# A change to a kernel

A Trainium2 kernel in Tile. Each change is traced through the code before it is run; then its result is given, and at the end why.

## The inputs

From the reference program:

~~~python
kernel_name = 'mk_gnn_ffn_d1_gnn_r8_8d9202'
~~~

The reference program's inputs, by name, type and shape:

~~~text
x: float32 [6250, 256]
src: int32 [206250]
dst: int32 [206250]
L0_gnn_W: float32 [256, 256]
L0_gnn_b: float32 [256]
L0_gnn_prelu_a: float32 [256]
L0_ffn_Wr: float32 [256, 8]
L0_ffn_br: float32 [8]
L0_ffn_W1: float32 [8, 256, 512]
L0_ffn_b1: float32 [8, 512]
L0_ffn_W2: float32 [8, 512, 256]
L0_ffn_b2: float32 [8, 256]
L0_ffn_gamma: float32 [256]
L0_ffn_beta: float32 [256]
~~~

## The kernel

This version passes the check below. Parts that the changes do not touch are left out, as marked.

~~~python
import itertools
import math
from contextlib import ExitStack
import concourse.bass as bass
import concourse.tile as tile
from concourse import mybir
from concourse.bass import ds
from concourse.masks import make_identity
from concourse._compat import with_exitstack
F32 = mybir.dt.float32
BF16 = mybir.dt.bfloat16
F32R = mybir.dt.float32r
F16 = mybir.dt.float16
I32 = mybir.dt.int32
I16 = mybir.dt.int16
AF = mybir.ActivationFunctionType
OP = mybir.AluOpType
AX = mybir.AxisListType
# ... lines 19 to 21 left out
P = 128
FAR = 16383
LN_EPS = 1e-5
# ... lines 25 to 29 left out
def gnn_moe_kernel(
    ctx: ExitStack,
    tc: tile.TileContext,
    x: bass.AP,
    src: bass.AP,
    dst: bass.AP,
    gnn_w: bass.AP,
    gnn_b: bass.AP,
    prelu_a: bass.AP,
    wr: bass.AP,
    br: bass.AP,
    w1: bass.AP,
    b1: bass.AP,
    w2: bass.AP,
    b2: bass.AP,
    gamma: bass.AP,
    beta: bass.AP,
    out: bass.AP,
):
    nc = tc.nc
    N, D = x.shape
    (E,) = src.shape
    NE, _, FF = w1.shape
    NT = -(-N // P)
    ND = D // P
    NF = FF // P
    NCH = -(-E // P)
    NSB = -(-NCH // P)
    NPAD = NT * P
    NC = -(-NPAD // (2 * P))
    NPR = NC * P
    PK = 2 * NT
# ... lines 62 to 74 stand in the diff
    GE = GC * P
    NQ = 14
    NGT = (NT - 4) * QT // (NQ + QT)
    NDT = NT - NGT
    G0 = NDT - 1 - -(-NGT * NQ // QT)
    GM = -(-GC // NQ)
    assert E >= GE and NQ > QT and G0 >= 2
    const = ctx.enter_context(tc.tile_pool(name="const", bufs=1))
    big = ctx.enter_context(tc.tile_pool(name="big", bufs=1))
    main = ExitStack()
    wide = main.enter_context(tc.tile_pool(name="wide", bufs=1))
    ap = main.enter_context(tc.tile_pool(name="ap", bufs=1))
    slots = main.enter_context(tc.tile_pool(name="slots", bufs=1))
    op2 = main.enter_context(tc.tile_pool(name="oh", bufs=2))
    dram = ctx.enter_context(tc.tile_pool(name="dram", bufs=1, space=bass.MemoryType.DRAM))
    def rows_of(i):
        return min(P, N - i * P)
    def node_rows(i):
        r = rows_of(i)
        return [(0, i * P, r)] + ([(r, 0, P - r)] if r < P else [])
    def bcast_row(pool, v, name, eng):
        t = pool.tile([P, v.shape[0]], F32, name=name)
# ... lines 97 to 109 stand in the diff
    bad_i = big.tile([P, 1], I32, name="bad_i")
    mean2 = big.tile([P, NT], F32, name="mean2")
# ... lines 112 to 118 stand in the diff
    g_first = big.tile([P, NGT], F32, name="g_first")
    g_at = big.tile([P, NGT], I32, name="g_at")
    x1_d = dram.tile([NPAD, D], F32, name="x1_d")
    hp2 = [None] * NB_T
    pk_d = dram.tile([NSB * P * P, 2], F32, name="pk_d")
    ident_r = const.tile([P, P], F32R, name="ident_r")
    ident = ident_r.bitcast(F32)
    ident_b = const.tile([P, P], BF16, name="ident_b")
    iota_f = const.tile([P, P], F32, name="iota_f")
    ones = const.tile([P, P], F32, name="ones")
    acc = const.tile([P, D], F32, name="acc")
    back = const.tile([P, NE], F32, name="back")
    iota2 = wide.tile([P, P, 2], BF16, name="iota2")
    keyT = wide.tile([P, NPR], BF16, name="keyT")
    loT = wide.tile([P, NPR], BF16, name="loT")
    early = ap.tile([P, NT * P], F32, name="early", tag="a1")
    room = [0]
    def in_early(words, dtype):
        room[0] += words
        return early[:, room[0] - words : room[0]].bitcast(dtype)
    hk = []
    def h_room(i):
# ... lines 141 to 149 stand in the diff
    with ExitStack() as ph:
        ep = ph.enter_context(tc.tile_pool(name="ep", bufs=1))
        wp = ph.enter_context(tc.tile_pool(name="wp", bufs=1))
        xt_ = ph.enter_context(tc.tile_pool(name="xt_", bufs=2))
        ps_t = ph.enter_context(tc.tile_pool(name="ps_t", bufs=2, space=bass.MemoryType.PSUM))
        ps_h = ph.enter_context(tc.tile_pool(name="ps_h", bufs=2, space=bass.MemoryType.PSUM))
        ps_k = ph.enter_context(tc.tile_pool(name="ps_k", bufs=1, space=bass.MemoryType.PSUM))
        ps_c = ph.enter_context(tc.tile_pool(name="ps_c", bufs=1, space=bass.MemoryType.PSUM))
        fullb = E // (P * P)
        rest = E - fullb * P * P
        rrows, rcols = rest // P, rest % P
        edges = slots.tile([P, 2, NSB, P], I32, name="edges", tag="s1")
        def load_edges(t, v, pad, eng):
# ... lines 163 to 174 left out
            if rcols:
                eng.dma_start(
                    out=t[rrows : rrows + 1, fullb, :rcols],
                    in_=v[E - rcols : E].rearrange("(o e) -> o e", o=1),
                )
            return t
        xbs, x_two = {}, [None]
        def x_load(i):
            if i % 2 == 0:
                x_two[0] = slots.tile([P, 2, TB, D], F32, name="xb", tag=f"s{2 + i // 2}")
            xb = x_two[0][:, i % 2]
            full = min(TB, N // P - i * TB)
            r0 = i * TB * P
            nc.sync.dma_start(
                out=xb[:, :full, :],
                in_=x[r0 : r0 + full * P, :].rearrange("(t p) d -> p t d", p=P),
            )
            for t in range(full, TB):
# ... lines 193 to 203 stand in the diff
        nc.gpsimd.iota(g_i, pattern=[[1, NW], [NW, P]], base=0, channel_multiplier=0)
        g_h = in_early(NG // 2, F16)
        nc.vector.tensor_copy(g_h, g_i)
        mean_m = ep.tile([P, P], F32, name="mean_m")
        nc.vector.memset(mean_m, 1.0 / D)
        ones_b = ep.tile([P, 1], BF16, name="ones_b")
# ... lines 210 to 217 stand in the diff
        nc.gpsimd.memset(acc, 0.0)
        nc.gpsimd.memset(mean2[:, NT - 1 :], 0.0)
        nc.gpsimd.memset(rstd2[:, NT - 1 :], 0.0)
        gi = ep.tile([P, 2 * NGT + 1], I32, name="gi")
# ... lines 222 to 233 stand in the diff
        g_before = ep.tile([P, NGT], F32, name="g_before")
        nc.vector.tensor_scalar(g_before, gi[:, NGT : 2 * NGT], float(NDT), None, op0=OP.is_lt)
        g_part = ep.tile([P, 1], F32, name="g_part")
        nc.vector.tensor_copy(g_part, gi[:, 2 * NGT :])
# ... lines 238 to 254 stand in the diff
        w_c = w_sb
        for k in range(ND):
            nc.vector.tensor_tensor(w_c[:, k, :], w_sb[:, k, :], pw[:, 0], OP.subtract)
        pcnt = ps_c.tile([P, P], F32, name="pcnt")
        s_f = ep.tile([P, NSB], F32, name="s_f")
        cmps = [in_early(NG // 2, BF16) for _ in range(2)]
        nc.vector.tensor_scalar(
            s_f, dst_r[:, :, 0], 0.5, 1.0 / (2 * WP), op0=OP.add, op1=OP.mult
        )
        for b in range(NSB):
            cmp_ = cmps[b % 2]
            nc.vector.tensor_scalar(cmp_, g_h, s_f[:, b : b + 1], None, op0=OP.is_gt)
            for w in range(NW):
                nc.tensor.matmul(
# ... lines 269 to 277 stand in the diff
        pk = slots.tile([P, NSB, P, 2], F32, name="pk", tag="s0")
        hi_i = pk.bitcast(I32)[:, :, :, 1]
        pk_at = pk_d.rearrange("(b p e) f -> p b (e f)", p=P, e=P)
        for b in (slice(0, NSB // 2), slice(NSB // 2, NSB)):
            nc.vector.tensor_scalar(
                hi_i[:, b, :], src_r[:, b, :], 7, None, op0=OP.arith_shift_right
            )
            nc.vector.scalar_tensor_tensor(
                pk[:, b, :, 0], dst_r[:, b, :], float(NT), hi_i[:, b, :], op0=OP.mult, op1=OP.add
            )
            nc.vector.scalar_tensor_tensor(
                pk[:, b, :, 1], hi_i[:, b, :], float(-P), src_r[:, b, :],
                op0=OP.mult, op1=OP.add,
            )
            nc.sync.dma_start(
# ... lines 293 to 299 stand in the diff
        def h_step(m, between):
            if m < NH:
                nt = min(2, NT - 2 * m)
                pt = ps_t.tile([P, 2, ND, P], F32, name="pt")
                for t in range(nt):
                    i, at = divmod(2 * m + t, TB)
                    for k in range(ND):
                        nc.tensor.transpose(
                            pt[:, t, k, :], xbs[i][:, at, k * P : (k + 1) * P], ident
                        )
                xT = xt_.tile([P, 2, ND, P], F32, name="xT")
                nc.scalar.copy(xT[:, :nt], pt[:, :nt])
                turned[m] = nt, xT
            between()
            if m > 0:
                nt, xT = turned.pop(m - 1)
                p = ps_h.tile([P, 2, D], F32, name="p")
                for t in range(nt):
                    for k in range(ND):
                        nc.tensor.matmul(
# ... lines 320 to 326 stand in the diff
                h_step(m, between)
                n -= 1
            return n == 0
        st = ep.tile([P, NT, 6], F32, name="st")
# ... lines 331 to 337 stand in the diff
        wins, runs = {}, {}
        for w in range(NW):
            wins[w] = in_early(WE, I32)
            nc.gpsimd.indirect_dma_start(
# ... lines 342 to 371 stand in the diff
            if u * HG >= NDT * P // 2:
                return
            s = slice(u * HG, (u + 1) * HG)
            pair = []
            at, room_ = 0, unit().bitcast(BF16)
            for v, m in ((loT, P), (keyT, PK)):
                oh = room_[:, at : at + HG * m].rearrange("p (q m t) -> p q m t", m=m, t=2)
                at += HG * m
                nc.vector.tensor_tensor(
                    oh,
                    iota2[:, :m, :].unsqueeze(1).to_broadcast([P, HG // 2, m, 2]),
                    v[:, s].rearrange("p (q t) -> p q t", t=2).unsqueeze(2)
                    .to_broadcast([P, HG // 2, m, 2]),
                    OP.is_equal,
# ... lines 386 to 392 stand in the diff
            s = slice(w * WP, (w + 1) * WP)
            nc.vector.tensor_tensor(
                key, runs[w][:, :, :, 0], q_n[:, s].unsqueeze(2).to_broadcast([P, WP, P]),
                OP.subtract,
            )
        def turn_keys(w):
            key = kts.pop(w)
            s = slice(w * WP, (w + 1) * WP)
            lo = runs[w].rearrange("p j e f -> p j (e f)").bitcast(BF16)
            lo = lo.rearrange("p j (e f) -> p j e f", f=4)
            pks = [ps_k.tile([P, WP, P], BF16, name=f"pk{i}") for i in range(2)]
            for j in range(WP):
                nc.tensor.transpose(pks[0][:, j, :], key[:, j, :], ident_b)
            for j in range(WP):
                nc.tensor.transpose(pks[1][:, j, :], lo[:, j, :, 3], ident_b)
            for v, pk_ in ((keyT, pks[0]), (loT, pks[1])):
                nc.scalar.copy(
# ... lines 410 to 428 stand in the diff
        search(2)
# ... lines 430 to 502 stand in the diff
        br_bc = bcast_row(const, br, "br_bc", nc.sync)
        wr_sb = const.tile([P, ND, NE], F32, name="wr_sb")
        nc.sync.dma_start(out=wr_sb, in_=wr.rearrange("(k p) e -> p k e", p=P))
        np_ = main.enter_context(tc.tile_pool(name="np", bufs=3))
        sp_ = main.enter_context(tc.tile_pool(name="sp", bufs=2))
        gp = main.enter_context(tc.tile_pool(name="gp", bufs=6))
        og = main.enter_context(tc.tile_pool(name="og", bufs=2))
        ps_g = main.enter_context(tc.tile_pool(name="ps_g", bufs=1, space=bass.MemoryType.PSUM))
        ps_a = main.enter_context(tc.tile_pool(name="ps_a", bufs=4, space=bass.MemoryType.PSUM))
        ps_o = main.enter_context(tc.tile_pool(name="ps_o", bufs=3, space=bass.MemoryType.PSUM))
        BG = 4
        NBG = P // 2 // BG
        NHG = P // 2 // HG
        NBH = HG // BG
        tiles, pouts, xs, x1s = {}, {}, {}, {}
        def counts(n, b):
            if n >= NDT:
# ... lines 520 to 523 left out
            for i in range(BG):
                w = n * (P // 2) + b * BG + i
                oh_lo, oh_key = ohs[w // HG]
                q, t = divmod(w % HG, 2)
# ... lines 528 to 531 left out
            nc.scalar.copy(
# ... lines 533 to 535 left out
        def own(n):
            a = tiles[n][:, n, :]
            nc.vector.tensor_tensor(a, a.bitcast(F32), ident, OP.add)
        def sums(n, h0, h1):
            if h0 == 0:
                pouts[n] = ps_o.tile([P, 2, D], F32, name="po")
            for h in range(h0, h1):
                g = (n + 1 + h) % NT
                nc.tensor.matmul(
                    pouts[n].rearrange("p k d -> p (k d)"), tiles[n][:, g, :],
                    hp2[g // TB][:, g % TB].rearrange("p k d -> p (k d)"),
                    start=(h == 0), stop=(h == NT - 1),
                )
# ... lines 549 to 552 left out
        def node(n):
            x1 = sp_.tile([P, D], F32, name="x1")
            x1s[n] = x1
            nc.scalar.copy(x1, pouts[n][:, 0, :])
            nc.vector.tensor_tensor(x1, x1, pouts[n][:, 1, :], OP.add)
            nc.vector.scalar_tensor_tensor(
                x1, x1, dinv[:, n : n + 1], b_bc, op0=OP.mult, op1=OP.add
            )
            low = sp_.tile([P, D], F32, name="low")
            nc.vector.scalar_tensor_tensor(low, x1, 0.0, a_bc, op0=OP.min, op1=OP.mult)
            nc.vector.scalar_tensor_tensor(x1, x1, 0.0, low, op0=OP.max, op1=OP.add)
            nc.vector.tensor_tensor(x1, x1, xs.pop(n), OP.add)
            nc.sync.dma_start(out=x1_d[n * P : (n + 1) * P, :], in_=x1)
        def stat(n):
            x1 = x1s.pop(n)
            st = np_.tile([P, 6], F32, name="st2")
            mv = np_.tile([P, 2], F32, name="mv2")
            nc.vector.bn_stats(st, x1)
            nc.vector.bn_aggr(mv, st)
            r = rows_of(n)
            nc.vector.tensor_copy(mean2[:r, n : n + 1], mv[:r, 0:1])
            rs = rstd2[:, n : n + 1]
            nc.vector.tensor_scalar(rs[:r], mv[:r, 1:2], LN_EPS, None, op0=OP.add)
            nc.scalar.activation(rs[:r], rs[:r], AF.Sqrt)
            nc.vector.reciprocal(rs[:r], rs[:r])
            nc.vector.scalar_tensor_tensor(
                acc[:r], x1[:r], rs[:r], acc[:r], op0=OP.mult, op1=OP.add
            )
        def g_edges(g):
            if g >= NGT:
                return
            for v, t in ((src, g_src), (dst, g_dst)):
                nc.gpsimd.indirect_dma_start(
                    out=t[:, g, :], out_offset=None, in_=v.rearrange("(e o) -> e o", o=1),
                    in_offset=bass.IndirectOffsetOnAxis(ap=g_at[:, g : g + 1], axis=0),
                )
        def g_less(g):
            if g >= NGT:
                return
            nc.vector.scalar_tensor_tensor(
# ... lines 593 to 624 stand in the diff
                if j < NGT * GC:
                    g_rows[j] = gp.tile([P, 2 * D], F32R, name="rows")
                    nc.gpsimd.indirect_dma_start(
                        out=g_rows[j], out_offset=None, in_=hl_d,
                        in_offset=bass.IndirectOffsetOnAxis(
                            ap=g_src[:, j // GC, j % GC : j % GC + 1], axis=0
                        ),
                    )
        def g_chunks(q):
            g, r = divmod(q, NQ)
            return g, range(r * GC // NQ, (r + 1) * GC // NQ) if 0 <= g < NGT else ()
        def g_hot(q):
# ... lines 637 to 640 left out
            for i, c in enumerate(chunks):
                nc.scalar.activation(oh[:, i, :], iota_f, AF.Abs, bias=g_neg[:, g, c : c + 1])
            oh = oh[:, : len(chunks), :]
            nc.scalar.activation(oh, oh.bitcast(F32), AF.Relu, scale=-1.0, bias=1.0)
        def g_sums(q):
# ... lines 646 to 648 left out
            n = NDT + g
            if chunks[0] == 0:
                pouts[n] = ps_g.tile([P, 2, D], F32, name="pg")
                nc.tensor.matmul(
                    pouts[n].rearrange("p k d -> p (k d)"), ident_r,
                    hp2[n // TB][:, n % TB].rearrange("p k d -> p (k d)"),
# ... lines 655 to 657 left out
            for i, c in enumerate(chunks):
                nc.tensor.matmul(
                    pouts[n].rearrange("p k d -> p (k d)"), oh[:, i, :],
                    g_rows.pop(g * GC + c), start=False, stop=(c == GC - 1),
                )
# ... lines 663 to 704 stand in the diff
                q = (n - G0) * NHG + c
                g_hot(q)
                one_hots((n + 1) * NHG + c + 1)
                for b in range(NBH):
                    counts(n + 1, c * NBH + b)
                sums(n, c * NT // NHG, (c + 1) * NT // NHG)
                done, since = divmod(q, NQ)
                done += NDT - 1
                if since == 0 and NDT <= done < NT:
                    node(done)
                if c == 1 and n > 0:
                    node(n - 1)
                    if n + 2 < NDT:
# ... lines 718 to 720 left out
                if since == 2 and NDT <= done < NT:
                    stat(done)
                if since == NQ - QT and NDT - 1 <= done < NT - 1:
                    load(done + 1, "xg")
                if c == 3 and n > 0:
                    stat(n - 1)
                g_sums(q)
                if since == 1 and q > 0:
# ... lines 729 to 739 stand in the diff
            stat(done)
        stat(NDT - 1)
        order.close()
    TN = 4
# ... lines 744 to 746 left out
    late = ctx.enter_context(tc.tile_pool(name="late", bufs=1))
    hp = ctx.enter_context(tc.tile_pool(name="hp", bufs=2))
    xp = ctx.enter_context(tc.tile_pool(name="xp", bufs=AH + 3))
# ... lines 750 to 758 left out
    def take(i):
        yt = xp.tile([P, TN, D], F32, name="yt")
        xt = xp.tile([P, TN, D], F32, name="xt")
        xT = hp.tile([P, ND, TN * P], F32, name="xT2", bufs=AH + 1)
        ahead[i] = yt, xT, xt
        fill(i)
    def fill(i):
        t0, nt = groups[i]
        nc.sync.dma_start(
            out=ahead[i][2][:, :nt, :],
            in_=x1_d[t0 * P : (t0 + nt) * P, :].rearrange("(t p) d -> p t d", p=P),
        )
    def turn(i, ps_x, eng):
        t0, nt = groups[i]
        yt, xT, xt = ahead[i]
        px = ps_x.tile([P, ND, TN, P], F32, name="px")
        for t in range(nt):
# ... lines 776 to 784 left out
    def biases(i):
        _, nt = groups[i]
# ... lines 787 to 793 left out
    with ExitStack() as ph:
# ... lines 795 to 801 left out
        def route(rp, ps_r, beside, turns):
            junk = rp.tile([P, NT], F32, name="junk")
# ... lines 804 to 845 left out
            first = [col("i0"), col("i1")]
# ... lines 847 to 884 left out
        def otherwise():
            bad = nc.values_load(bad_i[0:1, 0:1], min_val=0, max_val=1)
            with tc.For_i(0, bad), ExitStack() as ph:
                fp = ph.enter_context(tc.tile_pool(name="fp", bufs=1))
                ps_f = ph.enter_context(tc.tile_pool(name="ps_f", bufs=1, space=bass.MemoryType.PSUM))
                NCF = E // P
                left = E - NCF * P
                NTF = N // P
# ... lines 893 to 912 left out
                def degrees(c):
                    d_i = of_chunk(dst, c, FAR, "d_i")
                    h_i = fp.tile([P, 1], I32, name="h_i")
                    nc.vector.tensor_scalar(h_i, d_i, 7, None, op0=OP.arith_shift_right)
                    l_i = fp.tile([P, 1], I32, name="l_i")
                    nc.vector.tensor_scalar(l_i, d_i, P - 1, None, op0=OP.bitwise_and)
                    hl_f = fp.tile([P, 2], F32, name="hl_f")
                    nc.vector.tensor_copy(hl_f[:, 0:1], h_i)
                    nc.vector.tensor_copy(hl_f[:, 1:2], l_i)
                    oh_h = fp.tile([P, NT], F32, name="oh_h")
                    nc.vector.tensor_scalar(oh_h, iota_f[:, :NT], hl_f[:, 0:1], None, op0=OP.is_equal)
                    oh_l = fp.tile([P, P], F32, name="oh_l")
                    nc.vector.tensor_scalar(oh_l, iota_f, hl_f[:, 1:2], None, op0=OP.is_equal)
                    pd = ps_f.tile([P, D], F32, name="pg")[:, :NT]
                    nc.tensor.matmul(pd, oh_l, oh_h, start=True, stop=True)
                    nc.vector.tensor_tensor(deg_f, deg_f, pd, OP.add)
# ... lines 929 to 937 left out
                def layernorm_of(v, mean, rstd):
                    st = fp.tile([P, 6], F32, name="st_o")
# ... lines 940 to 954 left out
                def scaled_h(t):
# ... lines 956 to 960 left out
                    pt = ps_f.tile([P, ND, P], F32, name="pt_o")
# ... lines 962 to 972 left out
                    at = total[:, NTF, :] if t is None else (
# ... lines 974 to 980 left out
                def messages(c):
# ... lines 982 to 984 left out
                    nc.gpsimd.indirect_dma_start(
                        out=g_f, out_offset=None, in_=hs_d,
                        in_offset=bass.IndirectOffsetOnAxis(ap=s_i2, axis=0),
# ... lines 988 to 990 left out
                    with tc.For_i(0, NT) as t:
# ... lines 992 to 996 left out
                        at = total[:, ds(t, 1), :].rearrange("p o d -> p (o d)")
                        nc.vector.tensor_tensor(at, at, pg, OP.add)
                def first_out(t):
                    at = total[:, NTF, :] if t is None else (
# ... lines 1001 to 1007 left out
                    lo = fp.tile([P, D], F32, name="lo_o")
# ... lines 1009 to 1040 left out
        with ExitStack() as once:
            rp = once.enter_context(tc.tile_pool(name="rp", bufs=1))
            ps_r = once.enter_context(
                tc.tile_pool(name="ps_r", bufs=1, space=bass.MemoryType.PSUM)
# ... lines 1045 to 1071 left out
    with ExitStack() as ph:
        op_ = ph.enter_context(tc.tile_pool(name="op", bufs=3))
# ... lines 1074 to 1077 left out
        def layer_1(i):
            t0, nt = groups[i]
# ... lines 1080 to 1093 left out
        def layer_2(i):
            t0, nt = groups[i]
            yt, _, xt = ahead.pop(i)
            hT = hTs.pop(i)
            st = op_.tile([P, TN, 6], F32, name="st3")
            mv = op_.tile([P, TN, 2], F32, name="mv3")
            rs = op_.tile([P, TN], F32, name="rs3")
# ... lines 1101 to 1162 left out
~~~

## The check

Each version is built for the chip and then run in the instruction-level simulator with its race detector on. The run must end, and the outputs must be finite and agree with the reference within bounds. A version can fail by a data race, a semaphore race, a deadlock, NaN or inf, wrong values, a read of memory that it has not written, or a refusal by the build. The simulator fills memory that was never written with NaN and refuses most reads of bytes that still belong to an earlier tile. Tile gives a tile its slot at its first write; tiles of one tag take their slots in the order in which the code first writes them, while other ready work may be reordered; a deadlock over slots is found when the kernel is built.

## Change 1, to the kernel above

~~~diff
--- before.py
+++ after.py
@@ -62,13 +62,15 @@
     TB = 7
     WP = 5
     WE = 512
-    mu = 2.0 * E / N
+    mu = 1.0 * E / N
+    WD = 2 * WP
     spans = [
-        (max(0, int(j * mu - 6 * math.sqrt(j * mu))),
-         min(WE, P + int(j * mu + 6 * math.sqrt(j * mu)))) for j in range(WP)
+        (max(0, int(k * mu - 6 * math.sqrt(k * mu))),
+         min(WE, P + int(k * mu + 6 * math.sqrt(k * mu)))) for k in range(WD)
     ]
-    whole = [(0, WE)] * WP
+    whole = [(0, WE)] * WD
     assert NT % TB == 0 and D == 2 * P and N % 2 == 0 and PK <= P and E >= WE and NC % WP == 0
+    assert N % (2 * NC) == 0
     NB_T = NT // TB
     QT = 4
     GC = 36
@@ -97,13 +99,17 @@
         eng.dma_start(out=t, in_=v.partition_broadcast(P))
         return t
     NW = NC // WP
-    WA = 3
+    WA = 5
     HG = 16
     def unit():
         return op2.tile([P, HG * (P + PK) // 2], F32, name="unit")
-    assert HG * (P + PK) // 2 >= WP * P * 2
+    assert HG * (P + PK) // 2 >= WP * P * 2 <= TB * D and NB_T % 2 == 1
     HK = NT // 2
-    assert NT == 2 * HK + 1
+    RAW = 30
+    SQ = 4
+    SL = -(-(E - 1) // (SQ * P))
+    SLOT = [1, 2, 3, 5, 6, 0, 4]
+    assert NT == 2 * HK + 1 and HK < RAW <= NT and SL < 2 * D
     dinv = big.tile([P, NT], F32, name="dinv")
     rs = big.tile([P, NT], F32, name="rs")
     sc = big.tile([P, NT], F32, name="sc")
@@ -112,7 +118,14 @@
     rstd2 = big.tile([P, NT], F32, name="rstd2")
     hs_d = dram.tile([NPAD, D], F32, name="hs_d")
     hl_d = dram.tile([NPAD, 2 * D], F32, name="hl_d")
-    tot = big.tile([P, 4], F32, name="tot")
+    tot = big.tile([P, SQ + 2], F32, name="tot")
+    lb = big.tile([P, 2 * NC + 1], F32, name="lb")
+    lo_s = big.tile([P, NW, WD], F32, name="lo_s")
+    hi_s = big.tile([P, NW, WD], F32, name="hi_s")
+    st_f = big.tile([P, NW], F32, name="st_f")
+    real = big.tile([P, 1], F32, name="real")
+    so_i = big.tile([P, SQ], I32, name="so_i")
+    deg_d = dram.tile([P, 2 * NC], F32, name="deg_d")
     g_src = big.tile([P, NGT, GC], I32, name="g_src")
     g_dst = big.tile([P, NGT, GC], I32, name="g_dst")
     g_neg = g_dst.bitcast(F32)
@@ -141,9 +154,8 @@
         t = ap.tile([P, NT * P], F32, name="hk", tag=f"a{i}")
         hk.append((i * HK, HK, t[:, : HK * D].rearrange("p (t d) -> p t d", d=D)))
     h_room(0)
-    hk2 = wide.tile([P, 1, D], F32, name="hk2")
     def h_at(n, m=1):
-        i = min(n // HK, 2)
+        i = n // HK
         return hk[i][2][:, n - i * HK : n - i * HK + m, :]
     order = ExitStack()
     order.enter_context(tc.manual_schedule(engines={PE, DVE, ACT, SP, POOL}))
@@ -193,11 +205,13 @@
                 for p0, r0, r in node_rows(i * TB + t):
                     nc.sync.dma_start(out=xb[p0 : p0 + r, t, :], in_=x[r0 : r0 + r, :])
             xbs[i] = xb
+            if i == NB_T - 1:
+                xbs[NB_T] = x_two[0][:, 1].rearrange("p t d -> p (t d)")
         w_sb = ep.tile([P, ND, D], F32, name="w_sb")
         nc.scalar.dma_start(out=w_sb, in_=gnn_w.rearrange("(k p) n -> p k n", p=P))
         dst_r = load_edges(edges[:, 0], dst, FAR, nc.sync)
         src_r = load_edges(edges[:, 1], src, 0, nc.scalar)
-        for i in range(2):
+        for i in range(3):
             x_load(i)
         NG = NW * P
         g_i = in_early(NG, I32)
@@ -210,8 +224,8 @@
         nc.vector.memset(ones_b, 1.0)
         ident_0 = ep.tile([P, P], F32, name="ident_0")
         make_identity(nc, ident_0)
-        q_i = ep.tile([P, NC], I32, name="q_i")
-        nc.gpsimd.iota(q_i, pattern=[[2, NC]], base=0, channel_multiplier=2 * NC)
+        q_i = ep.tile([P, 2 * NC + 1], I32, name="q_i")
+        nc.gpsimd.iota(q_i, pattern=[[1, 2 * NC + 1]], base=0, channel_multiplier=2 * NC)
         iota_i = in_early(2 * P, I32).rearrange("p (i t) -> p i t", t=2)
         nc.gpsimd.iota(iota_i, pattern=[[1, P], [0, 2]], base=0, channel_multiplier=0)
         nc.gpsimd.memset(ones, 1.0)
@@ -222,12 +236,16 @@
         nc.gpsimd.iota(gi[:, :NGT], pattern=[[P, NGT]], base=NDT * P, channel_multiplier=0)
         nc.gpsimd.iota(gi[:, NGT : 2 * NGT], pattern=[[-1, NGT]], base=0, channel_multiplier=1)
         nc.gpsimd.iota(gi[:, 2 * NGT :], pattern=[[0, 1]], base=0, channel_multiplier=GC)
-        q_f = ep.tile([P, NC], F32, name="q_f")
+        q_f = ep.tile([P, 2 * NC + 1], F32, name="q_f")
         nc.vector.tensor_copy(q_f, q_i)
-        q_a = ep.tile([P, NC], F32, name="q_a")
+        q_a = ep.tile([P, 2 * NC + 1], F32, name="q_a")
         nc.vector.tensor_scalar(q_a, q_f, -1.0, 0.5, op0=OP.mult, op1=OP.add)
         q_n = ep.tile([P, NC], F32, name="q_n")
-        nc.vector.tensor_scalar(q_n, q_f, float(NT), None, op0=OP.mult)
+        nc.vector.tensor_scalar(
+            q_n, q_f[:, : 2 * NC].rearrange("p (c t) -> p c t", t=2)[:, :, 0], float(NT), None,
+            op0=OP.mult,
+        )
+        nc.vector.tensor_scalar(real, q_f[:, 0:1], float(N), None, op0=OP.is_lt)
         nc.vector.tensor_copy(ident_r, ident_0)
         nc.vector.tensor_copy(ident_b, ident_0)
         nc.vector.tensor_copy(g_first, gi[:, :NGT])
@@ -238,17 +256,13 @@
         nc.vector.tensor_copy(iota_f, iota_i[:, :, 0])
         nc.vector.tensor_copy(iota2, iota_i)
         nc.vector.tensor_scalar(back, iota_f[:, :NE], float(NE), None, op0=OP.subtract)
-        base = ep.tile([P, NW, WP], F32, name="base")
-        for j in range(WP):
-            for wa, wz, (e0, e1) in ((0, NW - 1, spans[j]), (NW - 1, NW, whole[j])):
-                nc.gpsimd.memset(
-                    base[:, wa:wz, j], e0 + (e1 - e0) / 2.0 if j < WA else float(e0)
-                )
-        none = ep.tile([P, NC], F32, name="none")
-        nc.vector.tensor_scalar(none, q_f, float(N), float(WE), op0=OP.is_ge, op1=OP.mult)
-        nc.vector.tensor_tensor(
-            base, base, none.rearrange("p (w j) -> p w j", j=WP), OP.add
-        )
+        base = ep.tile([P, NW, WD], F32, name="base")
+        for k, (e0, e1) in enumerate(spans):
+            nc.gpsimd.memset(
+                base[:, : NW - 1, k], e0 + (e1 - e0) / 2.0 if k < WA else float(e0)
+            )
+        nc.gpsimd.memset(base[:, NW - 1, :WA], WE / 2.0)
+        nc.gpsimd.memset(base[:, NW - 1, WA:], 0.0)
         pw = ps_h.tile([P, 2, D], F32, name="p")
         for k in range(ND):
             nc.tensor.matmul(pw[:, 0], mean_m, w_sb[:, k, :], start=(k == 0), stop=(k == ND - 1))
@@ -269,9 +283,8 @@
                     pcnt[:, w : w + 1], cmp_[:, w * P : (w + 1) * P], ones_b,
                     start=(b == 0 and w == 0), stop=(b == NSB - 1), skip_group_check=True,
                 )
-        st_f = ep.tile([P, NW], F32, name="st_f")
         st_i = ep.tile([P, NW], I32, name="st_i")
-        st_a = ep.tile([P, NW, WP], F32, name="st_a")
+        st_a = ep.tile([P, NW, WD], F32, name="st_a")
         nc.vector.tensor_scalar(st_f, pcnt[:, :NW], 1.0, 0.0, op0=OP.subtract, op1=OP.max)
         nc.vector.tensor_scalar(st_f, st_f, float(P), float(E - WE), op0=OP.mult, op1=OP.min)
         nc.vector.tensor_copy(st_i, st_f)
@@ -293,7 +306,7 @@
                 out=pk_at[:, b, :], in_=pk[:, b].rearrange("p b e f -> p b (e f)")
             )
         nc.vector.tensor_tensor(
-            st_a, st_f.unsqueeze(2).to_broadcast([P, NW, WP]), base, OP.add
+            st_a, st_f.unsqueeze(2).to_broadcast([P, NW, WD]), base, OP.add
         )
         turned = {}
         NH = -(-NT // 2)
@@ -320,7 +333,12 @@
                             p[:, t], xT[:, t, k, :], w_c[:, k, :],
                             start=(k == 0), stop=(k == ND - 1),
                         )
-                nc.scalar.copy(h_at(2 * (m - 1), nt), p[:, :nt])
+                n = 2 * (m - 1)
+                if n < RAW:
+                    nc.scalar.copy(h_at(n, nt), p[:, :nt])
+                else:
+                    for t in range(nt):
+                        parts(n + t, p[:, t])
         steps = iter(range(NH + 1))
         def h_some(n, between=lambda: None):
             for m in itertools.islice(steps, n):
@@ -331,7 +349,7 @@
         def x_stats(i):
             for t in range(TB):
                 nc.vector.bn_stats(st[:, i * TB + t, :], xbs[i][:, t, :])
-        r_f = ep.tile([P, NC], F32, name="r_f")
+        r_f = ep.tile([P, 2 * NC + 1], F32, name="r_f")
         r_i = ep.tile([P, NC], I32, name="r_i")
         junk = in_early(WE // 2, BF16)
         junk_a = in_early(WE // 2, BF16)
@@ -342,30 +360,47 @@
                 out=wins[w], out_offset=None, in_=dst.rearrange("(e o) -> e o", o=1),
                 in_offset=bass.IndirectOffsetOnAxis(ap=st_i[:, w : w + 1], axis=0),
             )
+        for k, (e0, e1) in enumerate(spans):
+            nc.gpsimd.memset(lo_s[:, : NW - 1, k], float(e0) if e0 > 0 else -1.0)
+            nc.gpsimd.memset(hi_s[:, : NW - 1, k], float(e1))
+        nc.gpsimd.memset(lo_s[:, NW - 1, :], -1.0)
+        nc.gpsimd.memset(hi_s[:, NW - 1, :], float(WE))
+        nc.gpsimd.memset(tot, 0.0)
+        nc.gpsimd.iota(so_i, pattern=[[SL, SQ]], base=0, channel_multiplier=SQ * SL)
+        def below(w, c, e0, e1):
+            nc.vector.tensor_scalar(
+                junk[:, e0:e1], wins[w][:, e0:e1], q_f[:, c : c + 1], 0.0,
+                op0=OP.is_lt, op1=OP.add, accum_out=r_f[:, c : c + 1],
+            )
         def search(w):
-            c0 = w * WP
-            for j, (e0, e1) in enumerate(spans if w < NW - 1 else whole):
-                c = c0 + j
-                if j < WA:
+            c0 = w * WD
+            for k, (e0, e1) in enumerate(spans if w < NW - 1 else whole):
+                c = c0 + k
+                if k < WA:
                     nc.scalar.activation(
                         junk_a[:, e0:e1], wins[w][:, e0:e1], AF.Sign, bias=q_a[:, c : c + 1],
                         accum_out=r_f[:, c : c + 1],
                     )
                 else:
-                    nc.vector.tensor_scalar(
-                        junk[:, e0:e1], wins[w][:, e0:e1], q_f[:, c : c + 1], 0.0,
-                        op0=OP.is_lt, op1=OP.add, accum_out=r_f[:, c : c + 1],
-                    )
-            for j0, j1, by in ((WA, WP, 1.0), (0, WA, -0.5)):
+                    below(w, c, e0, e1)
+            if w == NW - 1:
+                below(w, c0 + WD, 0, WE)
+            for k0, k1, by in ((WA, WD, 1.0), (0, WA, -0.5)):
                 nc.vector.scalar_tensor_tensor(
-                    r_i[:, c0 + j0 : c0 + j1], r_f[:, c0 + j0 : c0 + j1], by, st_a[:, w, j0:j1],
+                    lb[:, c0 + k0 : c0 + k1], r_f[:, c0 + k0 : c0 + k1], by, st_a[:, w, k0:k1],
                     op0=OP.mult, op1=OP.add,
                 )
-            runs[w] = unit()[:, : WP * P * 2].rearrange("p (j e f) -> p j e f", j=WP, f=2)
-            for j in itertools.chain(range(WA, WP), range(WA)):
+            nc.vector.tensor_copy(
+                r_i[:, w * WP : (w + 1) * WP],
+                lb[:, c0 : c0 + WD].rearrange("p (j t) -> p j t", t=2)[:, :, 0],
+            )
+            at = xbs[NB_T - 1 + 1] if w == 2 else unit()
+            runs[w] = at[:, : WP * P * 2].rearrange("p (j e f) -> p j e f", j=WP, f=2)
+            for j in range(WP):
+                c = w * WP + j
                 nc.gpsimd.indirect_dma_start(
                     out=runs[w][:, j].rearrange("p e f -> p (e f)"), out_offset=None, in_=pk_d,
-                    in_offset=bass.IndirectOffsetOnAxis(ap=r_i[:, c0 + j : c0 + j + 1], axis=0),
+                    in_offset=bass.IndirectOffsetOnAxis(ap=r_i[:, c : c + 1], axis=0),
                 )
         ohs = {}
         def one_hots(u):
@@ -386,7 +421,6 @@
                 )
                 pair.append(oh)
             ohs[u] = pair
-        ev = slots.tile([P, NPR, 2], BF16, name="ev", tag=f"s{NB_T - 1}")
         kts = {}
         def keys(w):
             key = kts[w] = wp.tile([P, WP, P], BF16, name="key")
@@ -410,19 +444,62 @@
                     v.rearrange("s (p c) -> s p c", c=NC)[:, :, s],
                     pk_.rearrange("s c p -> s p c"),
                 )
-        def key_hots(w):
-            s = slice(w * WP, (w + 1) * WP)
-            k = keyT.rearrange("s (p c) -> s p c", c=NC)[:, :, s]
-            e = ev.rearrange("s (p c) j -> s p c j", c=NC)[:, :, s, :]
-            nc.vector.tensor_scalar(e[:, :, :, 0], k, float(NT), None, op0=OP.is_lt)
+        for i in range(3, NB_T):
+            x_load(i)
+        dm = ep.tile([P, NT], F32, name="dm")
+        va = ep.tile([P, NT], F32, name="va")
+        def x_rstd():
+            nc.vector.tensor_tensor(dm, st[:, :, 1], st[:, :, 4], OP.subtract)
+            nc.vector.tensor_tensor(va, st[:, :, 2], st[:, :, 5], OP.add)
+            nc.vector.scalar_tensor_tensor(dm, dm, 0.25, dm, op0=OP.mult, op1=OP.mult)
+            nc.vector.scalar_tensor_tensor(va, va, 1.0 / D, dm, op0=OP.mult, op1=OP.add)
+            nc.vector.tensor_scalar(va, va, LN_EPS, None, op0=OP.add)
+            nc.scalar.activation(rs, va, AF.Sqrt)
+            nc.vector.reciprocal(rs, rs)
+        deg = ep.tile([P, 2 * NC], F32, name="deg")
+        deg_r = ep.tile([NT, P], F32, name="deg_r")
+        def degrees():
+            nc.vector.tensor_tensor(deg, lb[:, 1:], lb[:, : 2 * NC], OP.subtract)
+            nc.vector.tensor_scalar(deg, deg, 0.0, real, op0=OP.max, op1=OP.mult)
+            nc.sync.dma_start(out=deg_d, in_=deg)
+            nc.sync.dma_start(
+                out=deg_r,
+                in_=deg_d.rearrange("p k -> (p k)")[:NPAD].rearrange("(t i) -> t i", i=P),
+            )
+        def scales():
+            pdeg = pcnt[:, NW : NW + NT]
+            nc.tensor.transpose(pdeg, deg_r, ident[:NT, :NT])
+            nc.scalar.activation(dinv, pdeg, AF.Sqrt, bias=1.0)
+            nc.vector.reciprocal(dinv, dinv)
+            nc.vector.tensor_tensor(sc, rs, dinv, OP.mult)
+        left = [min(TB, NT - i * TB) for i in range(NB_T)]
+        def parts(n, h):
+            i, t = divmod(n, TB)
+            if hp2[i] is None:
+                hp2[i] = slots.tile([P, TB, 2, D], F32R, name=f"hp{i}", tag=f"s{SLOT[i]}")
+            s = sc[:, n : n + 1]
+            hi, lo = (hp2[i][:, t, k, :] for k in range(2))
+            nc.scalar.activation(hi, h, AF.Copy, scale=s)
             nc.vector.scalar_tensor_tensor(
-                e[:, :, :, 1], k, float(2 * NT), e[:, :, :, 0], op0=OP.is_lt, op1=OP.subtract
-            )
-        for i in range(2, NB_T):
-            x_load(i)
+                lo, h, s, hi.bitcast(F32), op0=OP.mult, op1=OP.subtract
+            )
+            left[i] -= 1
+            if left[i] == 0:
+                nc.sync.dma_start(
+                    out=hl_d[i * TB * P : (i + 1) * TB * P, :]
+                    .rearrange("(t p) d -> p t d", p=P),
+                    in_=hp2[i].rearrange("p t k d -> p t (k d)").bitcast(F32),
+                )
+        kept = iter(range(RAW))
+        def kept_parts(k):
+            for n in itertools.islice(kept, k):
+                parts(n, h_at(n)[:, 0, :])
+        def turned_keys(w):
+            keys(w)
+            turn_keys(w)
         h_some(2)
         search(0)
-        h_some(2)
+        h_some(1)
         search(1)
         x_stats(0)
         h_some(2)
@@ -430,73 +507,55 @@
         x_stats(1)
         h_some(2)
         search(3)
+        x_stats(2)
+        h_some(2)
+        search(4)
+        degrees()
+        h_room(1)
+        x_stats(3)
+        turned_keys(0)
+        h_some(2)
+        x_stats(4)
+        turned_keys(1)
+        h_some(2)
+        x_stats(5)
         h_some(1)
-        search(4)
-        x_stats(2)
-        h_room(1)
-        hk.append((2 * HK, 1, hk2))
-        h_some(2)
-        dm = ep.tile([P, NT], F32, name="dm")
-        va = ep.tile([P, NT], F32, name="va")
-        for w in range(NW):
-            keys(w)
-            turn_keys(w)
-            if w + 3 < NB_T:
-                x_stats(w + 3)
-            if w + 4 == NB_T:
-                nc.vector.tensor_tensor(dm, st[:, :, 1], st[:, :, 4], OP.subtract)
-                nc.vector.tensor_tensor(va, st[:, :, 2], st[:, :, 5], OP.add)
-                nc.vector.scalar_tensor_tensor(dm, dm, 0.25, dm, op0=OP.mult, op1=OP.mult)
-                nc.vector.scalar_tensor_tensor(va, va, 1.0 / D, dm, op0=OP.mult, op1=OP.add)
-                nc.vector.tensor_scalar(va, va, LN_EPS, None, op0=OP.add)
-                nc.scalar.activation(rs, va, AF.Sqrt)
-            if w + 1 == NW:
-                nc.vector.reciprocal(rs, rs)
-            h_some(2 if w + 1 < NW else 1)
-            key_hots(w)
-        pdeg = pcnt[:, NW : NW + NT]
-        for n in range(NT):
-            nc.tensor.matmul(
-                pdeg[:, n : n + 1],
-                ev[:, n * P // 2 : (n + 1) * P // 2, :].rearrange("s i j -> s (i j)"), ones_b,
-                start=True, stop=True, skip_group_check=True,
-            )
-        deg = ep.tile([P, NT], F32, name="deg")
-        nc.vector.tensor_scalar(deg, pdeg, 1.0, None, op0=OP.add)
-        nc.scalar.activation(dinv, deg, AF.Sqrt)
-        nc.vector.reciprocal(dinv, dinv)
-        nc.vector.tensor_tensor(sc, rs, dinv, OP.mult)
-        def parts(n):
-            i, t = divmod(n, TB)
-            if t == 0:
-                hp2[i] = slots.tile([P, TB, 2, D], F32R, name=f"hp{i}", tag=f"s{i}")
-            h = h_at(n)[:, 0, :]
-            s = sc[:, n : n + 1]
-            hi, lo = (hp2[i][:, t, k, :] for k in range(2))
-            nc.scalar.activation(hi, h, AF.Copy, scale=s)
-            nc.vector.scalar_tensor_tensor(
-                lo, h, s, hi.bitcast(F32), op0=OP.mult, op1=OP.subtract
-            )
-        ns = iter(range(NT))
-        def some_parts(k):
-            for n in itertools.islice(ns, k):
-                parts(n)
-        made = 0
-        while h_some(1, lambda: some_parts(3)):
+        turned_keys(2)
+        x_stats(6)
+        h_some(1)
+        x_rstd()
+        h_some(1)
+        scales()
+        made = RAW // 2
+        while h_some(1, lambda: kept_parts(2)):
             made += 1
-            if made in (3, 5):
-                one_hots(made // 4)
+            if made == RAW // 2 + 2:
+                turned_keys(3)
+            if made == RAW // 2 + 4:
+                turned_keys(4)
+            if made in (RAW // 2 + 5, RAW // 2 + 7):
+                one_hots((made - RAW // 2 - 5) // 2)
+        kept_parts(21 - 2 * (NH + 1 - RAW // 2 - 1))
+        in_tile = ep.tile([NT, 1], F32, name="in_tile")
+        nc.vector.tensor_reduce(in_tile, deg_r, AX.X, OP.add)
+        many = ep.tile([NT, 2], F32, name="many")
+        nc.vector.tensor_scalar(
+            many[:, 0:1], g_before[:NT, 0:1], -1.0, 1.0, op0=OP.mult, op1=OP.add
+        )
+        nc.vector.scalar_tensor_tensor(
+            tot[:NT, SQ + 1 : SQ + 2], in_tile, float(GE), many[:, 0:1],
+            op0=OP.is_gt, op1=OP.mult,
+        )
+        g_sum = ep.tile([NT, NGT], F32, name="g_sum")
+        nc.vector.tensor_scalar(g_sum, g_before[:NT], in_tile, None, op0=OP.mult)
         pto = ps_h.tile([P, 2, D], F32, name="p")
-        nc.tensor.matmul(pto[:NT, 0, :P], deg, ones, start=True, stop=True)
-        tto = ep.tile([P, P], F32, name="tto")
-        nc.scalar.copy(tto[:NT], pto[:NT, 0, :P])
-        nc.tensor.matmul(pto[:, 1, :NGT], tto[:NT], g_before[:NT], start=True, stop=True)
+        nc.tensor.matmul(pto[:, 0, :NGT], ones[:NT], g_sum, start=True, stop=True)
         g_s = ep.tile([P, NGT], F32, name="g_s")
-        nc.vector.tensor_tensor(g_s, pto[:, 1, :NGT], g_first, OP.subtract)
-        nc.vector.tensor_scalar(g_s, g_s, 0.0, float(E - GE), op0=OP.max, op1=OP.min)
+        nc.vector.tensor_scalar(
+            g_s, pto[:, 0, :NGT], 0.0, float(E - GE), op0=OP.max, op1=OP.min
+        )
         nc.vector.tensor_scalar(g_at, g_s, g_part, None, op0=OP.add)
-        nc.vector.tensor_reduce(tot[:, 3:4], deg[:, NDT:], AX.X, OP.add)
-        nc.vector.tensor_reduce(tot[:, 0:1], deg, AX.X, OP.add)
+        nc.vector.tensor_scalar(so_i, so_i, float(E - 1 - SL), None, op0=OP.min)
     with main:
         b_bc = bcast_row(wide, gnn_b, "b_bc", nc.sync)
         a_bc = bcast_row(wide, prelu_a, "a_bc", nc.sync)
@@ -593,32 +652,60 @@
                 g_neg[:, g, :], g_dst[:, g, :], -1.0,
                 g_first[:, g : g + 1].to_broadcast([P, GC]), op0=OP.mult, op1=OP.add,
             )
+        sorts = []
+        def g_sorts():
+            for q in range(SQ):
+                t = gp.tile([P, 2 * D], I32, name="piece", tag="rows")
+                nc.gpsimd.indirect_dma_start(
+                    out=t[:, : SL + 1], out_offset=None, in_=dst.rearrange("(e o) -> e o", o=1),
+                    in_offset=bass.IndirectOffsetOnAxis(ap=so_i[:, q : q + 1], axis=0),
+                )
+                sorts.append(t)
+        def g_sorted(q):
+            t = sorts[q]
+            some = sp_.tile([P, D], F32, name="low").bitcast(BF16)[:, :SL]
+            nc.vector.scalar_tensor_tensor(
+                some, t[:, :SL], 0.0, t[:, 1 : SL + 1], op0=OP.add, op1=OP.is_gt,
+                accum_out=tot[:, q : q + 1],
+            )
         def g_check():
-            least = np_.tile([P, 1], F32, name="least", bufs=1)
-            nc.vector.tensor_reduce(least, keyT, AX.X, OP.min)
-            nc.vector.tensor_scalar(tot[:, 1:2], least, 0.0, None, op0=OP.is_lt)
-            some = sp_.tile([P, D], F32, name="low").bitcast(BF16)[:, : NGT * GC]
-            flat = g_neg.rearrange("p g c -> p (g c)")
-            nc.vector.tensor_scalar(some, flat, 0.5, None, op0=OP.is_lt)
-            nc.vector.scalar_tensor_tensor(
-                some, flat, 0.5 - P, some, op0=OP.is_gt, op1=OP.mult
-            )
-            nc.vector.tensor_reduce(tot[:, 2:3], some, AX.X, OP.add)
-            nc.vector.tensor_tensor(tot[:, 2:3], tot[:, 3:4], tot[:, 2:3], OP.subtract)
-            pt = ps_o.tile([P, 2, D], F32, name="po")[:, 0, :3]
-            nc.tensor.matmul(pt, ones, tot[:, :3], start=True, stop=True)
-            bad_f = np_.tile([P, 3], F32, name="bad_f", bufs=1)
+            K = 2 * NC
+            some = sp_.tile([P, D], F32, name="low")
+            rel, bad = some[:, : K + 1], some[:, K + 1 : 2 * K + 2 + NC]
+            first = sp_.tile([P, D], F32, name="low")[:, : K + 1]
+            nc.vector.tensor_scalar(first, lb, float(E), None, op0=OP.is_lt)
+            nc.vector.tensor_tensor(
+                rel[:, :K].rearrange("p (w k) -> p w k", k=WD),
+                lb[:, :K].rearrange("p (w k) -> p w k", k=WD),
+                st_f.unsqueeze(2).to_broadcast([P, NW, WD]), OP.subtract,
+            )
+            nc.vector.tensor_tensor(rel[:, K:], lb[:, K:], st_f[:, NW - 1 :], OP.subtract)
+            nc.vector.tensor_tensor(
+                bad[:, :K], rel[:, :K], hi_s.rearrange("p w k -> p (w k)"), OP.is_ge
+            )
+            nc.vector.tensor_scalar(bad[:, K : K + 1], rel[:, K:], float(WE), None, op0=OP.is_ge)
+            nc.vector.tensor_tensor(bad[:, : K + 1], bad[:, : K + 1], first, OP.mult)
+            nc.vector.tensor_tensor(
+                rel[:, :K], rel[:, :K], lo_s.rearrange("p w k -> p (w k)"), OP.is_le
+            )
+            nc.vector.tensor_tensor(bad[:, :K], bad[:, :K], rel[:, :K], OP.add)
+            a, z = (
+                lb[:, t : t + K].rearrange("p (c t) -> p c t", t=2)[:, :, k]
+                for t, k in ((0, 0), (1, 1))
+            )
+            nc.vector.tensor_tensor(bad[:, K + 1 :], z, a, OP.subtract)
             nc.vector.tensor_scalar(
-                bad_f[:, 0:1], pt[:, 0:1], float(E + NPAD), None, op0=OP.not_equal
-            )
-            nc.vector.scalar_tensor_tensor(
-                bad_f[:, 0:1], pt[:, 1:2], 0.5, bad_f[:, 0:1], op0=OP.is_gt, op1=OP.max
-            )
-            nc.vector.scalar_tensor_tensor(
-                bad_f[:, 0:1], pt[:, 2:3], float(NGT * P), bad_f[:, 0:1],
-                op0=OP.not_equal, op1=OP.max,
-            )
-            nc.vector.tensor_copy(bad_i, bad_f[:, 0:1])
+                bad[:, K + 1 :], bad[:, K + 1 :], float(P), None, op0=OP.is_gt
+            )
+            nc.vector.tensor_reduce(tot[:, SQ : SQ + 1], bad, AX.X, OP.add)
+            nc.vector.tensor_tensor(
+                tot[:, SQ : SQ + 1], tot[:, SQ : SQ + 1], real, OP.mult
+            )
+            pt = ps_o.tile([P, 2, D], F32, name="po")[:, 0, : SQ + 2]
+            nc.tensor.matmul(pt, ones, tot, start=True, stop=True)
+            bad_f = np_.tile([P, 1], F32, name="bad_f", bufs=1)
+            nc.vector.tensor_reduce(bad_f, pt, AX.X, OP.add)
+            nc.vector.tensor_scalar(bad_i, bad_f, 0.5, None, op0=OP.is_gt)
         g_rows, g_hots, g_put = {}, {}, itertools.count()
         def fetch(n):
             for j in itertools.islice(g_put, n):
@@ -663,42 +750,34 @@
             fetch(len(chunks))
         for n in range(3):
             load(n)
-        def keep(i):
-            nc.sync.dma_start(
-                out=hl_d[i * TB * P : (i + 1) * TB * P, :].rearrange("(t p) d -> p t d", p=P),
-                in_=hp2[i].rearrange("p t k d -> p t (k d)").bitcast(F32),
-            )
+        g_sorts()
+        for g in range(3):
+            g_edges(g)
         def counts_of(n, c):
             for b in range(NBH):
                 counts(n, c * NBH + b)
-        kept, summed = 0, 0
-        for n in ns:
-            parts(n)
-            if n % TB == TB - 1 or n == HK + 2:
-                for kept in range(kept, (n + 1) // TB):
-                    keep(kept)
-                kept = (n + 1) // TB
-            if n == HK + 2:
-                counts_of(0, 0)
-                counts_of(0, 1)
-                one_hots(2)
-            if n == HK + 5:
-                counts_of(0, 2)
-                one_hots(3)
-            if n == HK + 7:
-                counts_of(0, 3)
-            if n > HK + 7:
-                sums(0, summed, n)
-                summed = n
+        kept_parts(HK - 21)
+        counts_of(0, 0)
+        one_hots(2)
+        counts_of(0, 1)
+        one_hots(3)
+        kept_parts(2)
+        counts_of(0, 2)
+        kept_parts(2)
+        counts_of(0, 3)
+        kept_parts(RAW)
         own(0)
         one_hots(NHG)
         one_hots(NHG + 1)
-        sums(0, summed, NT)
-        for c in range(NHG):
+        sums(0, 0, NT // 2)
+        counts_of(1, 0)
+        one_hots(NHG + 2)
+        counts_of(1, 1)
+        one_hots(NHG + 3)
+        sums(0, NT // 2, NT)
+        for c in range(2, NHG):
             counts_of(1, c)
             one_hots(NHG + 2 + c) if c < 3 else None
-        for g in range(3):
-            g_edges(g)
         assert NHG == QT
         for n in range(1, NDT):
             for c in range(NHG):
@@ -729,11 +808,13 @@
                     g_edges(q // NQ + 3)
                 if since == 9 and q > 0:
                     g_less(q // NQ + 3)
+                if n == 1:
+                    g_sorted(c)
             if n == max(G0 - 2, 1):
                 for g in range(3):
                     g_less(g)
                 fetch(6)
-            if n == NDT - 3:
+            if n == max(G0 - 2, 1) + 2:
                 g_check()
         node(NDT - 1)
         if since < 2:
~~~

### Trace

1. The diff in order.
   - Constants: `mu` halves, `WD = 10`, spans over `k` in 0..9, `WA = 5`, new `RAW`, `SQ`, `SL`, `SLOT`.
   - `big` pool: `tot` widened; new `lb [P, 2*NC+1]`, `lo_s`, `hi_s`, `st_f`, `real`, `so_i`; DRAM `deg_d`.
   - `hk2` removed, `h_at` indexes only `hk[0..1]`.
   - `x_load`: spare half of the last x tile kept as `xbs[NB_T]`; three early loads.
   - `q_i`, `q_f`, `q_a`, `r_f` widened to `2*NC+1`; `base`, `st_a` to `WD`.
   - `h_step`: from `RAW` on, PSUM `p` goes straight to `parts`.
   - `search`: a bound per node into `lb`, even columns into `r_i`, runs[2] in the spare half.
   - `key_hots`, `ev` and the degree matmuls removed; degrees come by subtracting bounds, through DRAM and a transpose into `pcnt`.
   - `parts` with `SLOT` tags and `left` counts; new order of steps; new `g_s` sum.
   - Main phase: `g_sorts`, `g_sorted`, new `g_check`, new order of counts and sums.

2. Sizes. `NT == 2*HK+1`, `NT % 7 == 0`, `PK = 2*NT <= 128`, and a seven-entry `SLOT` give `NT = 49`, `NB_T = 7`, `HK = 24`, `NH = 25`. Then `NC = ceil(6272/256) = 25`, `NW = 5`, `NPAD = 6272`. `lb` has 51 columns, and so do `q_f` and `r_f`. `2*HK + 1 = 49` holds, and 24 < 30 <= 49 holds.

3. Do the h steps reach `hk[1]` before it exists? Steps before `h_room(1)`: 2+1+2+2+2 = 9, so m = 0..8, writing n up to 14. After it: 2, 2, 1 gives m = 9..13; m = 13 writes n = 24, the first in `hk[1]`. m = 15 writes n = 28, 29, and m = 16 has n = 30, which goes to `parts`. `h_at` never needs index 2, so removing `hk2` is sound. `hk[1]` shares tag `a1` with `early`; the last printed uses of `wins` and `junk` are in `search(4)`, before `h_room(1)`.

4. Loop counts of `parts`. m = 16..25 gives ten trips, `made` = 16..25. `kept_parts(2)` ten times gives n = 0..19; then `21 - 2*(25+1-15-1)` = 1 gives n = 20. Later 3, 2, 2 and the remainder reach 30. `parts(30..48)` come from `p`. `left[4] = 7` counts 28..34 and empties when 29 arrives, so the `hl_d` store of that block follows all its writes. Each n is covered once.

5. Slots. hp0 on s1 replaces `edges`, whose readers are the count and `pk` code, already past. hp4 on s6 has no printed earlier tenant. hp5 on s0 replaces `pk` after its stores. hp6 on s4 starts at n = 42 (m = 22), after tiles 28..41 were transposed by m = 20. hp1 on s2 and hp2 on s3 start at kept 7 and 14, with tiles 0..27 long turned. hp3 on s5 starts at kept 21 in the main phase, after m = 24 turned tile 48 and `turned_keys(2)` read runs[2]. No cycle there.

6. Units, two slots. runs[0], runs[1], then runs[3] needs the release of runs[0], whose readers in `turned_keys(0)` come after `search(4)`. Does this close a cycle? Only Pool waits; DVE, ACT and PE work up to `turned_keys(0)` needs `wins`, gathered earlier, and runs[0], also gathered earlier. `degrees` uses the SP queue. Then runs[4] needs `turned_keys(1)`. `one_hots(0)` at made 20 follows `turned_keys(3)` at 17 and `turned_keys(4)` at 19. No deadlock.

7. Operands of `parts` from PSUM: the ACT copy reads `p[:, t]`; the DVE op has one PSUM tensor and SBUF `hi`. The Trainium skill's page on PSUM allows one PSUM tensor input per Vector instruction. The second t puts ACT and DVE on one bank of the same tile, which Tile orders. Legal.

8. Who writes `lb`, all 51 columns, before `degrees`? The only write in the diff is in `search`:
   `lb[:, c0 + k0 : c0 + k1], r_f[:, c0 + k0 : c0 + k1], by, st_a[:, w, k0:k1]` for (5, 10) and (0, 5).
   w = 0: c0 = 0, columns 5..9 and 0..4. w = 2: c0 = 20, columns 20..29. w = 4: c0 = 40, columns 45..49 and 40..44. Total: 0..49. Column 50 is missing.

9. Does the extra line fill it? `if w == NW - 1: below(w, c0 + WD, 0, WE)` runs with c = 50 and puts its count in `accum_out=r_f[:, c : c + 1]`, that is `r_f[:, 50]`. Nothing copies `r_f[:, 50]` to `lb[:, 50]`; the later reads of `r_f` stop at column 49. `lb` is a name new in this diff, so no left-out, unchanged line can write it. No memset of `lb` stands beside those of `lo_s`, `hi_s` and `tot`.

10. First reader: `nc.vector.tensor_tensor(deg, lb[:, 1:], lb[:, : 2 * NC], OP.subtract)`. `lb[:, 1:]` is columns 1..50, so on all 128 partitions column 50 is read without ever being written. `lb` is in `big` with `bufs=1`, its own slot, so the bytes hold the NaN fill. `deg[:, 49]` would be NaN; whatever the max with 0.0 makes of it, node 50p+49 has no valid degree. `g_check` later reads `lb[:, K:]` too.

11. The other new paths. `deg_d` flat [:6272] as 49 x 128 puts node 50p+k in the right place, and `pdeg` is columns 5..53 of `pcnt`, whose counts were read into `st_f`. The transpose of `[49, 128]` with `ident[:49, :49]` gives `[128, 49]`. In `g_check`, `bad` spans 51..126, 76 wide = 51 + 25, within 256. The four `piece` tiles use tag `rows` of six buffers and are read at n = 1. Both `low` tiles in `g_check` fit two buffers. Growth in `big` is under 1 KiB and `hk2` gives 1 KiB back; the full space sum cannot be formed.

12. Weighing. The slot, order and shape changes close in the printed lines. The missing write of `lb[:, 50]` is certain on every schedule and is met at `degrees()`, before any output. The event is a read of bytes never written; it may surface as the NaN they hold, which is the nearest alternative label. The forecast is a failure by a read of unwritten memory.

Verdict before the run: it reads memory that it has not written, or goes out of bounds (chance of passing: 3 in 100).

### Result

The version read memory that it had not written, or went out of bounds.

~~~text
RuntimeError: Attempt to read data for sbuf tensor lb_84 (id: 13) accessed memory that's partially uninitialized
~~~

## Trying a fix

Steps 8 to 10 found this fault: `lb_84` in the message is the tile `lb`, and the partial gap is its column 50, first read through `lb[:, 1:]`. A repair has to add the last window start to `r_f[:, 50]` and store it there, right after the count.

~~~diff
--- before.py
+++ after.py
@@ -386,4 +386,7 @@
             if w == NW - 1:
                 below(w, c0 + WD, 0, WE)
+                nc.vector.tensor_tensor(
+                    lb[:, c0 + WD :], r_f[:, c0 + WD :], st_f[:, w:], OP.add
+                )
             for k0, k1, by in ((WA, WD, 1.0), (0, WA, -0.5)):
                 nc.vector.scalar_tensor_tensor(
~~~

The new write covers the one missing column before `degrees()` reads it. The count spans the whole window from `st_f[:, 4]`, with no offset to add, so the sum is the true bound. No tile or slot is added. The risk lies beyond the first stop: `g_check` may flag a bound at exactly `e1` and start the fallback, or the new main-phase order may hold a fault not yet reached. A pass is more likely than not. Chance of passing: 72 in 100.

The patched version passed the check.

The run confirms that `lb` is now filled before its readers and that no second fault stops this check; the patched version was not run on a chip. The patch cures the fault, adds only the order that the data needs, and gives up nothing of the change. The try calls the sum the true bound without a condition: that holds only where the bound lies inside the last window, and the test of `rel[:, K:]` against `WE` in `g_check` is there for the other case. The forecast's doubt about a bound at exactly `e1` stays open: a pass does not show whether `otherwise` took the fallback. No other place needs the same write.

## Why change 1 failed

The rule comes from the code and the check: every byte that a Vector instruction reads must have been written, so a table whose closing extra column is read by one needs a write for that column too. Before the change no bound was subtracted from its neighbour: the table was `r_i` with `NC` columns, the loops over `WP` filled it whole, and the degrees came from `ev` through matmuls.

A chip would be harmed too (not run): column 50 would hold leftover bytes, and `deg[:, 49]` feeds `dinv` and `sc`. A leftover 0 would be clamped to degree 0 and would trip none of the tests in `g_check`, so the fallback would not rescue it.

The trace in hindsight. The forecast was right for the right cause. Steps 8, 9 and 10 decide it, and they hold. Recounted and confirmed: h steps m = 0..8 before `h_room(1)`, ten loop trips, one further `kept_parts` node, the slot tenants, and the 76-wide `bad`. Step 3 is one node short where it has the steps before `h_room(1)` writing n up to 14: m = 8 writes nodes 14 and 15, still far below 24, so its conclusion stands. Step 5 leans on left-out lines for the tenancy of s6, and step 11 leaves the full space sum open. The patched version, which differs only by the new write, settles both doubts as far as the check goes, along with the slot-deadlock question of step 6.

To carry over. When a change replaces a table by one with a closing extra column, list the columns that each write fills against the widest slice read, and check that the extra value reaches the table itself rather than only the scratch tensor that holds its count.
